# A change to a kernel

A Trainium2 kernel in raw Bass. Each change is traced through the code before it is run; then its result is given, and at the end why.

## The inputs

From the reference program:

~~~python
kernel_name = 'mk_dlrm_tower_d1_rec_r8_039e06'
~~~

The reference program's inputs, by name, type and shape:

~~~text
dense_ctx: float32 [512, 16]
ids: int32 [512, 32]
tbl_0: float32 [125000, 64]
tbl_1: float32 [1000, 64]
tbl_2: float32 [1250, 64]
tbl_3: float32 [125000, 64]
tbl_4: float32 [12500, 64]
tbl_5: float32 [1000, 64]
tbl_6: float32 [1000, 64]
tbl_7: float32 [1250, 64]
tbl_8: float32 [12500, 64]
tbl_9: float32 [1250, 64]
tbl_10: float32 [1250, 64]
tbl_11: float32 [125000, 64]
tbl_12: float32 [1250, 64]
tbl_13: float32 [1250, 64]
tbl_14: float32 [1000, 64]
tbl_15: float32 [1250, 64]
tbl_16: float32 [12500, 64]
tbl_17: float32 [1000, 64]
tbl_18: float32 [1000, 64]
tbl_19: float32 [1250, 64]
tbl_20: float32 [1000, 64]
tbl_21: float32 [12500, 64]
tbl_22: float32 [1250, 64]
tbl_23: float32 [12500, 64]
tbl_24: float32 [12500, 64]
tbl_25: float32 [1250, 64]
tbl_26: float32 [1250, 64]
tbl_27: float32 [1000, 64]
tbl_28: float32 [12500, 64]
tbl_29: float32 [1250, 64]
tbl_30: float32 [1250, 64]
tbl_31: float32 [1000, 64]
W_top1: float32 [272, 512]
b_top1: float32 [512]
W_top2: float32 [512, 256]
b_top2: float32 [256]
W_top3: float32 [256, 1]
L0_rec_W0: float32 [128, 1024]
L0_rec_b0: float32 [128]
L0_rec_W1: float32 [128, 4096]
L0_rec_b1: float32 [128]
~~~

## The kernel

This version passes the check below. Lines that stand in the diff are not repeated here, as marked.

~~~python
from contextlib import ExitStack
import numpy as np
import concourse.bass as bass
from concourse import mybir
B, F, DE, H = 512, 32, 64, 128
P = 128
# ... lines 7 to 47 stand in the diff
    with ExitStack() as ctx:
        def sb(name, shape, dt=f32):
# ... lines 50 to 95 stand in the diff
        b64 = sb("b64", [P, 2])
        bt1s, bt2s, wt3s = sb("bt1s", [P, 4]), sb("bt2s", [P, 2]), sb("wt3s", [P, 2])
        psum = ctx.enter_context(nc.psum_tensor("psum", [P, 8, 512], f32))
        bank = [psum[:, i, :] for i in range(8)]
        ids_in, cross_in, near_in, small_in = sem("ids_in"), sem("cross_in"), sem("near_in"), sem("small_in")
        w1_in = [sem(f"w1_in{i}") for i in range(4)]
        w0z_in, mlp_in = sem("w0z_in"), sem("mlp_in")
        id_zero, id_done = sem("id_zero"), sem("id_done")
        gathered = [sem(f"gathered{i}") for i in range(NQ)]
# ... lines 105 to 136 stand in the diff
            sp.dma_start(idx[:, :, :], ids).then_inc(ids_in, 16)
            sp.dma_start(CROSS, cross_a).then_inc(cross_in, 16)
            sp.dma_start(CROSS_B, cross_b).then_inc(cross_in, 16)
# ... lines 140 to 162 stand in the diff
        @block.gpsimd
        def _(pool):
            pool.memset(ident[:, :], 0.0).then_inc(id_zero, 1)
            pool.wait_ge(id_zero, 1)
            pool.affine_select(out=ident[:, :], in_=ident[:, :], compare_op=ALU.not_equal, fill=1.0, base=0,
                               pattern=[[-1, P]], channel_multiplier=1).then_inc(id_done, 1)
            pool.wait_ge(ids_in, 16)
            for c in range(NC):
                if c >= 2:
                    pool.wait_ge(wrapped, c - 1)
                for f in range(F):
                    if c and f % 8 == 0:
                        pool.wait_ge(gathered[f // 8], 128 * c)
                    if c >= 2 and f % 4 == 0:
                        pool.wait_ge(x_mm, NG * (c - 2) + f // 4 + 1)
                    pool.indirect_dma_start(
                        out=XG[:, c % 2, f, :], out_offset=None, in_=tables[f],
                        in_offset=bass.IndirectOffsetOnAxis(ap=idx[:, c, f:f + 1], axis=0),
                    ).then_inc(gathered[f // 8], 16)
        @block.vector
        def _(dve):
# ... lines 184 to 234 stand in the diff
                v.tensor_copy(in_main(at, [[2 * XW, BP], [NS + F, 2], [1, NS]]),
                              in_main(at + HF, [[2 * XW, BP], [NS, 2], [1, NS]])).then_inc(xt_full, 1)
                dve.wait_ge(xt_full, c + 1)
            def products(c, k):
# ... lines 239 to 267 stand in the diff
                    products(c + 1, 0)
            for k in (1, 3):
                dve.wait_ge(h1_mm, k + 1)
                v.tensor_scalar(H1[:, k, :], bank[k], bt1s[:, k:k + 1], 0.0, ALU.add, ALU.max).then_inc(h1_ev, 1)
            dve.wait_ge(h2_mm, 2)
            v.tensor_scalar(H2[:, 1, :], bank[5], bt2s[:, 1:2], 0.0, ALU.add, ALU.max).then_inc(h2_ev, 1)
        @block.scalar
        def _(act):
# ... lines 276 to 282 stand in the diff
                act.dma_start(dst, src).then_inc(small_in, 16)
            for m in range(F):
                act.wait_ge(v_mm, m + 1)
# ... lines 286 to 296 stand in the diff
                xt = XT[:, c % 2]
                at = NS + 4 * g
                copy(xt[0:64, :, at:at + 4], src[0:64, 0:BP, :])
                n = 4 if g < NG - 1 else 3
                last = copy(xt[64:128, :, at + 1:at + 1 + n], src[64:128, BP:P, 0:n])
# ... lines 302 to 350 stand in the diff
            act.wait_ge(h2_mm, 1)
            a.activation(H2[:, 0, :], bank[4], ACT.Relu, bias=bt2s[:, 0:1]).then_inc(h2_ev, 1)
            act.wait_ge(y_mm, 1)
            copy(Y[:, :], bank[6][0:1, :]).then_inc(y_ev, 1)
        @block.tensor
        def _(pe):
            mm, transpose = nc.tensor.matmul, nc.tensor.transpose
            for n in range(2 * F):
                m = n % F
                if n == 0:
# ... lines 361 to 383 stand in the diff
                if g % 2 and g < 7:
                    pe.wait_ge(gathered[g // 2 + 1], 128 * (c + 1))
                if g == 7:
                    pe.wait_ge(wrapped, c + 1)
                if (use := ("x", c, g)) in pair_before:
                    pe.wait_ge(*pair_out[pair_before[use]])
                for i in range(4):
                    last = transpose(bank[pair_bank[use]][:, i * P:(i + 1) * P],
                                     XG[:, c % 2, 4 * g + i:4 * g + i + 2, :].rearrange("p f d -> p (f d)"), ident[:, :])
                last.then_inc(x_mm, 1)
# ... lines 394 to 479 stand in the diff
                mm(bank[k], WT1[:, 1, cols], ZT[:, 1, :], start=False, stop=False)
                mm(bank[k], WT1C[:, cols], CTX[:, :], start=False, stop=True).then_inc(h1_mm, 1)
            pe.wait_ge(h1_ev, 4)
            for n in range(2):
                for k in range(4):
                    last = mm(bank[4 + n], WT2[:, k, n * P:(n + 1) * P], H1[:, k, :], start=k == 0, stop=k == 3)
                last.then_inc(h2_mm, 1)
            pe.wait_ge(h2_ev, 2)
            for k in range(2):
                last = mm(bank[6][0:1, :], wt3s[:, k:k + 1], H2[:, k, :], start=k == 0, stop=k == 1)
            last.then_inc(y_mm, 1)
def kernel(**inputs):
    import concourse.bacc as bacc
    from concourse.bass_utils import run_bass_kernel_spmd
# ... lines 494 to 509 stand in the diff
        "b0": a["L0_rec_b0"].reshape(H, 1), "b1": a["L0_rec_b1"].reshape(H, 1),
        "ctxt": a["dense_ctx"].T, "wt1": a["W_top1"], "bt1": a["b_top1"].reshape(4, P).T,
        "wt2": a["W_top2"], "bt2": a["b_top2"].reshape(2, P).T, "wt3": a["W_top3"].reshape(2, P).T,
    }
    arrays = {n: np.ascontiguousarray(x) for n, x in arrays.items()}
    nc = bacc.Bacc("TRN2", target_bir_lowering=False, num_devices=1)
    d = {n: nc.dram_tensor(f"in_{n}", x.shape, mybir.dt.from_np(x.dtype), kind="ExternalInput").ap()
         for n, x in arrays.items()}
    out = nc.dram_tensor("out", (B, 1), mybir.dt.float32, kind="ExternalOutput").ap()
    build(nc, d["ids"], [d[f"tbl_{f}"] for f in range(F)], d["near_a"], d["near_b"], d["cross_a"], d["cross_b"],
          d["w1t"], d["w0z"], d["b0"], d["b1"], d["ctxt"], d["wt1"], d["bt1"], d["wt2"], d["bt2"], d["wt3"], out)
    r = run_bass_kernel_spmd(nc, [{f"in_{n}": x for n, x in arrays.items()}], core_ids=[0])
    return r.results[0]["out"]
~~~

## The check

Each version is built for the chip and then run in the instruction-level simulator with its race detector on. The run must end, and the outputs must be finite and agree with the reference within bounds. A version can fail by a data race, a semaphore race, a deadlock, NaN or inf, wrong values, a read of memory that it has not written, or a refusal by the build. The simulator fills memory that was never written with NaN and refuses most reads of bytes that still belong to an earlier tile.

## Change 1, to the kernel above

~~~diff
--- before.py
+++ after.py
@@ -7,41 +7,39 @@
 NC = B // P
 HF = F // 2
 NS = HF // 2
-NN = 2 * (NS * HF + NS)
 NX = HF * HF
-NL = NN + 1
+NBK = 2 * NS
+BW = HF + 4
+NP = NBK * BW
+NQ = 4
+CW = NP // NQ
+TB = HF + 1
+NT = NBK // NQ * TB
+NN = NT + 1
 BP = P // 2
 KB = 4
 NK = BP // KB
-CL = 2 * P
-CX = CL + F
-NP = CX + F
 XW = HF + NS
 PPS = 3
 F1, F2 = 512, 256
 DC = 16
-NQ = 4
 NG = 8
-XK = 7
-NDT = F // 2 + 2
+NDT = (NN + 3) // 4
+DK = 9
 def bank_uses():
-    pair, seven = [("x", 0, g) for g in range(NG)], []
+    uses = [("x", 0, g) for g in range(NG)]
     for c in range(NC):
         for k in range(NK):
-            d = [("d", 0, n) for n in range(3 * k, 3 * k + 3)] if c == 0 and 3 * k < NDT else []
-            pair += d[:1]
-            if k:
-                pair.append(("t", c, k - 1))
-                seven.append(("t2", c, k - 1))
-            pair += d[1:]
-            if c < NC - 1 and XK <= k < XK + NG:
-                pair.append(("x", c + 1, k - XK))
-        pair.append(("t", c, NK - 1))
-        seven.append(("t2", c, NK - 1))
-        if c:
-            seven.append(("z0", c - 1, 0))
-    seven.append(("z0", NC - 1, 0))
-    return pair, {u: n for n, u in enumerate(seven)}
+            if c == 0:
+                uses += [("d", 0, n) for n in coefficient_groups(k)]
+            if c < NC - 1 and k % 2:
+                uses.append(("x", c + 1, k // 2))
+    return uses
+def coefficient_groups(k):
+    if k < DK:
+        return range(0)
+    first = 2 * (k - DK)
+    return range(first, NDT if k == NK - 1 else first + 2)
 def build(nc, ids, tables, near_a, near_b, cross_a, cross_b, w1t, w0z, b0, b1, ctxt, wt1, bt1, wt2, bt2, wt3, out):
     f32, i32 = mybir.dt.float32, mybir.dt.int32
     ALU, ACT = mybir.AluOpType, mybir.ActivationFunctionType
@@ -50,46 +48,38 @@
             return ctx.enter_context(nc.sbuf_tensor(name, shape, dt))
         def sem(name):
             return ctx.enter_context(nc.semaphore(name))
-        xt_n, t_n, t2_n = BP * 2 * XW, 2 * F * P, 2 * F * F
-        T_AT = 2 * xt_n
-        T2_AT = T_AT + 2 * t_n
-        MAIN_N = T2_AT + 2 * t2_n
-        F_AT, W1_AT = T_AT + t_n, T2_AT
-        D_AT = F_AT - F * NL
-        assert F_AT + F * NX <= T2_AT and W1_AT + F * H <= MAIN_N and D_AT >= xt_n
+        xt_n, u_n = BP * 2 * XW, CW * P
+        U_AT = 2 * xt_n
+        D_AT = U_AT + u_n
+        MAIN_N = U_AT + 2 * u_n
         main = sb("main", [P, MAIN_N])
-        XT = main[:, 0:T_AT].rearrange("p (c b m) -> p c b m", c=2, m=2 * XW)
-        T = main[:, T_AT:T2_AT].rearrange("p (c t n b) -> p c t n b", c=2, t=2, b=BP)
-        T2 = main[:, T2_AT:MAIN_N].rearrange("p (c m b) -> p c m b", c=2, b=BP)
-        FX = main[:, F_AT:F_AT + F * NX].rearrange("p (m n) -> p m n", m=F)
-        D = main[:, D_AT:F_AT].rearrange("p (m n) -> p m n", m=F)
-        W1T = main[:, W1_AT:W1_AT + F * H].rearrange("p (m o) -> p m o", m=F)
-        H2 = main[:, 0:2 * B].rearrange("p (k b) -> p k b", k=2)
-        wt = T_AT + t_n
-        WT1 = main[:, wt:wt + 2 * F1].rearrange("p (k n) -> p k n", k=2)
-        WT1C = main[0:DC, wt + 2 * F1:wt + 3 * F1]
-        WT2 = main[:, wt + 3 * F1:wt + 3 * F1 + 4 * F2].rearrange("p (k n) -> p k n", k=4)
+        XT = main[:, 0:U_AT].rearrange("p (c b m) -> p c b m", c=2, m=2 * XW)
+        U = main[:, U_AT:MAIN_N].rearrange("p (c n h b) -> p c n h b", c=2, h=2, b=BP)
+        W1T = main[:, U_AT:U_AT + F * H].rearrange("p (m o) -> p m o", m=F)
+        near_at = U_AT + F * H
+        NEAR, NEAR_B = [main[:, near_at + i * NQ * NN:near_at + (i + 1) * NQ * NN].rearrange("p (q n) -> p q n", q=NQ)
+                        for i in range(2)]
+        cross_at = near_at + 2 * NQ * NN
+        CROSS, CROSS_B = [main[:, cross_at + i * NX:cross_at + (i + 1) * NX] for i in range(2)]
+        assert cross_at + 2 * NX <= D_AT and NN <= CW
+        D = main[:, D_AT:D_AT + NN * P].rearrange("p (n q m) -> p n q m", q=NQ, m=F)
+        coef = sb("coef", [P, NN * H])
+        DT = coef[:, :].rearrange("p (n o) -> p n o", o=H)
+        FX = coef[:, 0:F * NX].rearrange("p (m n) -> p m n", m=F)
         def in_main(at, dims):
             return bass.AP(main[:, 0:1].tensor, at, [[MAIN_N, P]] + dims)
+        def in_fx(at, dims):
+            return bass.AP(coef[:, 0:1].tensor, at, [[NN * H, P]] + dims)
         PP = sb("PP", [P, PPS, KB, NP])
-        U = sb("U", [P, 2, 2 * CL])
-        U2 = sb("U2", [P, 2, 2 * 2 * F])
-        DT = sb("DT", [P, F, 2, H])
-        DLT = sb("DLT", [P, 8, H])
-        GL = sb("GL", [P, 2, 8, BP])
-        GG = sb("GG", [P, 2, 8, BP])
         W0Z = sb("W0Z", [P, 8, H])
         ZT = sb("ZT", [P, 2, B])
         XG = sb("XG", [P, 2, F + 1, DE])
+        WT1, WT1C, WT2 = sb("WT1", [P, 2, F1]), sb("WT1C", [DC, F1]), sb("WT2", [P, 4, F2])
         H1 = XG[:, 0, 0:F, :].rearrange("p f d -> p (f d)").rearrange("p (k b) -> p k b", k=4)
-        DL = GL[:, :, :, :].rearrange("p a m b -> p (a m b)").rearrange("p (m q r) -> p m q r", m=8, q=4)
-        gg = GG[:, :, :, :].rearrange("p a m b -> p (a m b)")
-        NEAR, NEAR_B = gg[:, 0:NN], gg[:, NL:NL + NN]
-        B0_NEAR, NEAR_L = gg[:, NN:NL], gg[:, 0:NL]
-        zt = ZT[:, :, :].rearrange("p z b -> p (z b)")
-        CROSS, CROSS_B = zt[:, 0:NX], zt[:, NX:2 * NX]
+        spent = PP[:, 0:2].rearrange("p s b n -> p (s b n)")
+        H2 = spent[:, 0:2 * B].rearrange("p (k b) -> p k b", k=2)
+        Y = spent[0:1, 2 * B:3 * B]
         CTX = sb("CTX", [DC, B])
-        Y = U[0:1, 0, :]
         ident = sb("ident", [P, P])
         idx = sb("idx", [P, NC, F], i32)
         b0s, b1s = sb("b0s", [P, 1]), sb("b1s", [P, 1])
@@ -105,32 +95,26 @@
         zeroed = sem("zeroed")
         cross_sum, near_sum, b_sum = sem("cross_sum"), sem("near_sum"), sem("b_sum")
         v_mm, v_ev = sem("v_mm"), sem("v_ev")
-        moved, left = sem("moved"), sem("left")
+        moved = sem("moved")
         dt_mm = sem("dt_mm")
         pair_act, pair_dve = sem("pair_act"), sem("pair_dve")
         x_mm = sem("x_mm")
-        b7_ev = sem("b7_ev")
         xt_full, wrapped = sem("xt_full"), sem("wrapped")
-        pp_ready = sem("pp_ready")
+        pp_ready, e_ready = sem("pp_ready"), sem("e_ready")
         t_mm, u_ev = sem("t_mm"), sem("u_ev")
-        tr_mm = sem("tr_mm")
-        g_in = sem("g_in")
-        z1_mm, z1_ev, z0_mm, z0_ev = sem("z1_mm"), sem("z1_ev"), sem("z0_mm"), sem("z0_ev")
+        z_mm, z_ev = sem("z_mm"), sem("z_ev")
         h1_mm, h1_ev, h2_mm, h2_ev = sem("h1_mm"), sem("h1_ev"), sem("h2_mm"), sem("h2_ev")
         y_mm, y_ev, out_done = sem("y_mm"), sem("y_ev"), sem("out_done")
-        pair_uses, use7 = bank_uses()
+        pair_uses = bank_uses()
         pair_bank, pair_out, counts = {}, {}, {pair_act: 0, pair_dve: 0}
         for i, use in enumerate(pair_uses):
-            by = pair_dve if use[0] == "d" and use[2] % 3 != 1 else pair_act
+            by = pair_dve if use[0] == "d" and use[2] % 2 else pair_act
             counts[by] += 1
             pair_bank[use] = 4 + i % 2
             pair_out[use] = by, counts[by]
         pair_before = dict(zip(pair_uses[2:], pair_uses))
         def coefficient_slot(n):
-            if n < F // 2:
-                return DT[:, 2 * n:2 * n + 2, :, :].rearrange("p a b o -> p (a b o)")
-            n -= F // 2
-            return DLT[:, 4 * n:4 * n + 4, :].rearrange("p a o -> p (a o)")
+            return coef[:, 4 * n * H:min(4 * n + 4, NN) * H]
         block = ctx.enter_context(nc.Block())
         @block.sync
         def _(sp):
@@ -140,23 +124,9 @@
             for i in range(4):
                 sp.dma_start(W1T[:, 8 * i:8 * i + 8, :], w1t[:, 8 * i:8 * i + 8, :]).then_inc(w1_in[i], 16)
             sp.dma_start(W0Z[:, :, :], w0z).then_inc(w0z_in, 16)
-            for c in range(NC):
-                sp.wait_ge(b7_ev, use7["t2", c, NK - 1] + 1)
-                if c:
-                    sp.wait_ge(z0_mm, c)
-                else:
-                    sp.wait_ge(dt_mm, NDT)
-                for q in range(4):
-                    for h in range(2):
-                        for dst, r in ((GL, 0), (GG, F)):
-                            sp.dma_start(
-                                dst[32 * q:32 * q + 32, h, :, :],
-                                T2[64 * h + r:64 * h + r + F, c % 2, 8 * q:8 * q + 8, :],
-                            ).then_inc(g_in, 16)
-                if c == NC - 1:
-                    sp.dma_start(WT1, wt1[0:2 * P, :].rearrange("(k p) n -> p k n", p=P)).then_inc(mlp_in, 16)
-                    sp.dma_start(WT1C, wt1[2 * P:, :]).then_inc(mlp_in, 16)
-                    sp.dma_start(WT2, wt2.rearrange("(k p) n -> p k n", p=P)).then_inc(mlp_in, 16)
+            sp.dma_start(WT1[:, :, :], wt1[0:2 * P, :].rearrange("(k p) n -> p k n", p=P)).then_inc(mlp_in, 16)
+            sp.dma_start(WT1C[:, :], wt1[2 * P:, :]).then_inc(mlp_in, 16)
+            sp.dma_start(WT2[:, :, :], wt2.rearrange("(k p) n -> p k n", p=P)).then_inc(mlp_in, 16)
             sp.wait_ge(y_ev, 1)
             sp.dma_start(out.rearrange("b o -> o b"), Y[:, :]).then_inc(out_done, 16)
             sp.wait_ge(out_done, 16)
@@ -184,51 +154,55 @@
             v = nc.vector
             dve.wait_ge(cross_in, 32)
             v.tensor_tensor(CROSS, CROSS, CROSS_B, ALU.add).then_inc(cross_sum, 1)
-            v.memset(PP[:, :, :, CL + 2 * NS:CL + 2 * NS + 1], 1.0).then_inc(zeroed, 1)
-            v.memset(PP[:, :, :, CL + 2 * NS + 1:CX], 0.0).then_inc(zeroed, 1)
-            v.memset(DL[:, :, :, 2 * NS + 1:F], 0.0).then_inc(zeroed, 1)
+            ends = PP[:, :, :, :].rearrange("p s b (n w) -> p (s b) n w", w=BW)
+            v.memset(ends[:, :, 0:1, BW - 1], 1.0).then_inc(zeroed, 1)
+            v.memset(ends[:, :, 1:NBK, BW - 1], 0.0).then_inc(zeroed, 1)
+            v.memset(NEAR[:, 1:NQ, NT:NN], 0.0).then_inc(zeroed, 1)
             dve.wait_ge(near_in, 48)
-            tiles, tiles_b = [x[:, 0:CL].rearrange("p (g n) -> p g n", g=2)[:, :, HF:] for x in (NEAR, NEAR_B)]
-            v.tensor_tensor(tiles, tiles, tiles_b, ALU.add).then_inc(near_sum, 1)
-            v.tensor_tensor(NEAR[:, CL:], NEAR[:, CL:], NEAR_B[:, CL:], ALU.add).then_inc(near_sum, 1)
+            for q, n in ((0, HF), (1, 0)):
+                v.tensor_tensor(NEAR[:, q::2, n:NT], NEAR[:, q::2, n:NT], NEAR_B[:, q::2, n:NT], ALU.add).then_inc(near_sum, 1)
             dve.wait_ge(small_in, 96)
             v.tensor_scalar_mul(b64[:, 0:1], b0s[:, :], float(DE)).then_inc(b_sum, 1)
             v.tensor_scalar_mul(b64[:, 1:2], b1s[:, :], float(DE)).then_inc(b_sum, 1)
             def move(half, second):
                 if half == 0:
-                    m0, col, mm, jj, ss = HF, 0, 1, NX + HF, (NX if second else HF)
-                    base = F_AT
+                    m0, mm, jj, ss = HF, 1, NX + HF, (NX if second else HF)
+                    base = 0
                 else:
-                    m0, col, mm, jj, ss = 0, P, HF, NX + 1, (NX if second else 1)
-                    base = F_AT + HF * NX
+                    m0, mm, jj, ss = 0, HF, NX + 1, (NX if second else 1)
+                    base = HF * NX
                 turn = 1 if half else -1
                 for s in range(1 if second else 0, NS + 1):
                     if s == NS:
-                        parts, at = ((0, NS),), D_AT + m0 * NL + CL + half * NS
+                        parts = (0, 4), (4, NS)
                     else:
                         cut = HF - s if half else s
-                        parts, at = ((0, cut), (cut, HF)), D_AT + m0 * NL + col + s * HF
+                        parts = (0, cut), (cut, HF)
                     for j0, j1 in parts:
                         if j1 == j0:
                             continue
-                        d = in_main(at + j0, [[NL, HF], [1, j1 - j0]])
+                        if s == NS:
+                            q, n, step = 2 * half + j0 // 4, HF, TB
+                        else:
+                            q, n, step = 2 * half + s // 4, s % 4 * TB + j0, 1
+                        d = in_main(D_AT + n * P + q * F + m0, [[1, HF], [step * P, j1 - j0]])
                         other = (j0 + turn * s) % HF
                         off = base + j0 * (jj - ss) + other * ss
-                        last = v.tensor_tensor(d, d, in_main(off, [[mm, HF], [jj, j1 - j0]]), ALU.add)
-                last.then_inc(moved, 1)
+                        last = v.tensor_tensor(d, d, in_fx(off, [[mm, HF], [jj, j1 - j0]]), ALU.add)
+                        if (s, j1) == (NS, NS):
+                            last.then_inc(moved, 1)
+                        yield
+            def moves(half):
+                yield from move(half, False)
+                dve.wait_ge(moved, 3 - 2 * half)
+                yield from move(half, True)
             def wrap_field(c):
                 dve.wait_ge(gathered[0], 128 * (c + 1))
                 v.tensor_copy(XG[:, c % 2, F, :], XG[:, c % 2, 0, :]).then_inc(wrapped, 1)
-            for n, half in enumerate((1, 0)):
-                dve.wait_ge(v_ev, F + HF * (n + 1))
-                move(half, False)
-                dve.wait_ge(moved, 2 * n + 1)
-                move(half, True)
-                if n == 0:
-                    wrap_field(0)
-            dve.wait_ge(moved, 4)
-            v.tensor_copy(DL[:, :, :, 0:2 * NS + 1],
-                          D[:, :, CL:].rearrange("p (q m) r -> p m q r", q=4)).then_inc(left, 1)
+            dve.wait_ge(v_ev, F + HF)
+            for _ in moves(1):
+                pass
+            wrap_field(0)
             def repeat(c):
                 dve.wait_ge(*pair_out["x", c, NG - 1])
                 at = (c % 2) * xt_n
@@ -239,29 +213,32 @@
                 n = NK * c + k
                 if n >= PPS:
                     dve.wait_ge(t_mm, n - PPS + 1)
-                pp = PP[:, n % PPS]
+                pp = PP[:, n % PPS].rearrange("p b (s w) -> p b s w", w=BW)
                 x0 = (c % 2) * xt_n + KB * k * 2 * XW + NS
                 for g in range(2):
                     at = x0 + g * HF
-                    v.tensor_tensor(pp[:, :, g * P:(g + 1) * P].rearrange("p b (s j) -> p b s j", s=NS),
+                    v.tensor_tensor(pp[:, :, g * NS:(g + 1) * NS, 0:HF],
                                     in_main(at, [[2 * XW, KB], [0, NS], [1, HF]]),
                                     in_main(at, [[2 * XW, KB], [2 * g - 1, NS], [1, HF]]), ALU.mult)
-                x = XT[:, c % 2, KB * k:KB * k + KB, NS:NS + F]
-                v.tensor_copy(pp[:, :, CX:NP], x)
-                x = x.rearrange("p b (g m) -> p b g m", g=2)
-                v.tensor_tensor(pp[:, :, CL:CL + 2 * NS].rearrange("p b (g m) -> p b g m", g=2),
+                x = XT[:, c % 2, KB * k:KB * k + KB, NS:NS + F].rearrange("p b (g m) -> p b g m", g=2)
+                v.tensor_tensor(pp[:, :, :, HF].rearrange("p b (g m) -> p b g m", g=2),
                                 x[:, :, :, 0:NS], x[:, :, :, NS:HF], ALU.mult).then_inc(pp_ready, 1)
             repeat(0)
             products(0, 0)
+            rest = moves(0)
+            dve.wait_ge(v_ev, 2 * F)
             for c in range(NC):
                 for k in range(1, NK):
                     products(c, k)
                     if c == 0:
-                        for n in range(3 * k - 3, min(3 * k, NDT)):
+                        for _ in range(4):
+                            next(rest, None)
+                        for n in coefficient_groups(k):
                             if pair_out["d", 0, n][0] is pair_dve:
                                 dve.wait_ge(dt_mm, n + 1)
-                                v.tensor_copy(coefficient_slot(n), bank[pair_bank["d", 0, n]]).then_inc(pair_dve, 1)
-                    if k == XK + NG - 2 and c < NC - 1:
+                                slot = coefficient_slot(n)
+                                v.tensor_copy(slot, bank[pair_bank["d", 0, n]][:, 0:slot.shape[1]]).then_inc(pair_dve, 1)
+                    if k == NK - 2 and c < NC - 1:
                         wrap_field(c + 1)
                 if c < NC - 1:
                     repeat(c + 1)
@@ -276,7 +253,7 @@
             a = nc.scalar
             def copy(dst, src):
                 return a.activation(dst, src, ACT.Copy)
-            for dst, src in ((NEAR, near_a), (NEAR_B, near_b), (B0_NEAR, b0)):
+            for dst, src in ((NEAR[:, :, 0:NT], near_a), (NEAR_B[:, :, 0:NT], near_b), (NEAR[:, 0, NT:NN], b0)):
                 act.dma_start(dst, src).then_inc(near_in, 16)
             for dst, src in ((b0s[:, :], b0), (b1s[:, :], b1), (bt1s[:, :], bt1), (bt2s[:, :], bt2),
                              (wt3s[:, :], wt3), (CTX[:, :], ctxt)):
@@ -286,11 +263,13 @@
                 copy(FX[:, m, :], bank[m % 4][:, 0:NX]).then_inc(v_ev, 1)
             for m in range(F):
                 act.wait_ge(v_mm, F + m + 1)
-                copy(D[:, m, :], bank[m % 4][:, 0:NL]).then_inc(v_ev, 1)
+                copy(D[:, :, :, m].rearrange("p n q -> p q n"),
+                     bank[m % 4][:, 0:NQ * NN].rearrange("p (q n) -> p q n", q=NQ)).then_inc(v_ev, 1)
             def dt_out(n):
                 if pair_out["d", 0, n][0] is pair_act:
                     act.wait_ge(dt_mm, n + 1)
-                    copy(coefficient_slot(n), bank[pair_bank["d", 0, n]]).then_inc(pair_act, 1)
+                    slot = coefficient_slot(n)
+                    copy(slot, bank[pair_bank["d", 0, n]][:, 0:slot.shape[1]]).then_inc(pair_act, 1)
             def x_out(c, g):
                 act.wait_ge(x_mm, NG * c + g + 1)
                 src = bank[pair_bank["x", c, g]].rearrange("p (m b) -> p b m", m=4)
@@ -302,49 +281,49 @@
                 if n == 3:
                     last = copy(xt[64:128, :, NS:NS + 1], src[64:128, BP:P, 3:4])
                 last.then_inc(pair_act, 1)
+            def e_columns(n):
+                c, k = divmod(n, NK)
+                act.wait_ge(*pair_out["x", c, NG - 1])
+                if n >= PPS:
+                    act.wait_ge(t_mm, n - PPS + 1)
+                copy(PP[:, n % PPS].rearrange("p b (s w) -> p b s w", w=BW)[:, :, :, HF + 1:HF + 3],
+                     XT[:, c % 2, KB * k:KB * k + KB, NS:NS + F].rearrange("p b (s w) -> p b s w", w=2)).then_inc(e_ready, 1)
             for g in range(NG):
                 x_out(0, g)
+            e_columns(0)
+            e_columns(1)
             act.wait_ge(b_sum, 2)
-            def moments_out(n):
+            def moments_out(c, k):
+                n = NK * c + k
                 act.wait_ge(t_mm, n + 1)
-                if n >= 2:
-                    act.wait_ge(tr_mm, n - 1)
-                src = psum[:, 2 * (n % 2):2 * (n % 2) + 2, :]
-                copy(U[:, n % 2, :].rearrange("p (q n) -> p q n", q=2), src[:, :, 0:CL])
-                copy(U2[:, n % 2, :].rearrange("p (q n) -> p q n", q=2), src[:, :, CL:NP]).then_inc(u_ev, 1)
-            def transposed_out(c, k):
-                n = NK * c + k
-                act.wait_ge(tr_mm, n + 1)
-                if k == 0 and c == 0:
-                    act.wait_ge(moved, 4)
-                if k == 0 and c >= 2:
-                    act.wait_ge(g_in, 256 * (c - 1))
-                src = bank[pair_bank["t", c, k]].rearrange("p (h t i m) -> p h t m i", h=2, t=2, i=KB)
-                for h in range(2):
-                    last = copy(T[:, (c + 1) % 2, :, F * h:F * h + F, KB * k:KB * k + KB], src[:, h])
-                last.then_inc(pair_act, 1)
-                copy(T2[:, c % 2, :, KB * k:KB * k + KB], bank[7][:, 0:P].rearrange("p (i m) -> p m i", i=KB)).then_inc(b7_ev, 1)
-            def z1_out(c):
-                act.wait_ge(z1_mm, c + 1)
-                a.activation(ZT[:, 1, P * c:P * c + P], bank[6][:, 0:P], ACT.Identity, bias=b64[:, 1:2]).then_inc(z1_ev, 1)
-            def z0_out(c):
-                act.wait_ge(z0_mm, c + 1)
-                a.activation(ZT[:, 0, P * c:P * c + P], bank[7][:, 0:P], ACT.Identity, bias=b64[:, 0:1]).then_inc(b7_ev, 1)
+                if c == 1 and k == 0:
+                    act.wait_ge(dt_mm, NDT)
+                if c >= 2 and k == 0:
+                    act.wait_ge(z_mm, c - 1)
+                copy(U[:, c % 2, :, :, KB * k:KB * k + KB].rearrange("p n h i -> p h n i"),
+                     psum[:, 2 * (n % 2):2 * (n % 2) + 2, 0:KB * CW].rearrange("p h (i n) -> p h n i", i=KB)).then_inc(u_ev, 1)
+            def z_out(c):
+                act.wait_ge(z_mm, c + 1)
+                cols = slice(c % 2 * P, c % 2 * P + P)
+                a.activation(ZT[:, 1, P * c:P * c + P], bank[6][:, cols], ACT.Identity, bias=b64[:, 1:2]).then_inc(z_ev, 1)
+                a.activation(ZT[:, 0, P * c:P * c + P], bank[7][:, cols], ACT.Identity, bias=b64[:, 0:1]).then_inc(z_ev, 1)
             for c in range(NC):
                 for k in range(NK):
-                    moments_out(NK * c + k)
-                    if k:
-                        transposed_out(c, k - 1)
-                    if c == 0 and 3 * k < NDT:
-                        dt_out(3 * k + 1)
-                    if c < NC - 1 and XK <= k < XK + NG:
-                        x_out(c + 1, k - XK)
-                transposed_out(c, NK - 1)
-                if c:
-                    z1_out(c - 1)
-                    z0_out(c - 1)
-            z1_out(NC - 1)
-            z0_out(NC - 1)
+                    moments_out(c, k)
+                    if c == 0:
+                        for n in coefficient_groups(k):
+                            dt_out(n)
+                    if c < NC - 1 and k % 2:
+                        x_out(c + 1, k // 2)
+                    if c < NC - 1 and k == NK - 1:
+                        e_columns(NK * c + k + 1)
+                        e_columns(NK * c + k + 2)
+                    elif k < NK - 2:
+                        e_columns(NK * c + k + 2)
+                    if c >= 2 and k == 0:
+                        z_out(c - 2)
+            z_out(NC - 2)
+            z_out(NC - 1)
             for k in (0, 2):
                 act.wait_ge(h1_mm, k + 1)
                 a.activation(H1[:, k, :], bank[k], ACT.Relu, bias=bt1s[:, k:k + 1]).then_inc(h1_ev, 1)
@@ -361,23 +340,21 @@
                     pe.wait_ge(cross_sum, 1)
                 if n == F:
                     pe.wait_ge(near_sum, 2)
+                    pe.wait_ge(zeroed, 3)
                 if n < F and m % 8 == 0:
                     pe.wait_ge(w1_in[m // 8], 16)
                 if n >= 4:
                     pe.wait_ge(v_ev, n - 3)
-                cols, pairs = (NX, CROSS) if n < F else (NL, NEAR_L)
+                cols, pairs = (NX, CROSS) if n < F else (NQ * NN, NEAR.rearrange("p q n -> p (q n)"))
                 mm(bank[m % 4][:, 0:cols], W1T[:, m, :], pairs, start=True, stop=True).then_inc(v_mm, 1)
             def coefficients(n):
                 pe.wait_ge(*pair_out[pair_before["d", 0, n]])
+                if n == 0:
+                    pe.wait_ge(moved, 4)
                 to = bank[pair_bank["d", 0, n]]
-                for i in range(4):
-                    src = D[:, 2 * n + i // 2, (i % 2) * P:(i % 2) * P + P] if n < 16 else \
-                        DL[:, 4 * (n - 16) + i, :, :].rearrange("p q r -> p (q r)")
-                    last = transpose(to[:, i * P:(i + 1) * P], src, ident[:, :])
+                for i in range(min(4, NN - 4 * n)):
+                    last = transpose(to[:, i * P:(i + 1) * P], D[:, 4 * n + i].rearrange("p q m -> p (q m)"), ident[:, :])
                 last.then_inc(dt_mm, 1)
-            def bank7(*use):
-                if use7[use]:
-                    pe.wait_ge(b7_ev, use7[use])
             def x_group(c, g):
                 if g == 0:
                     pe.wait_ge(gathered[0], 128 * (c + 1))
@@ -394,86 +371,59 @@
             pe.wait_ge(id_done, 1)
             for g in range(NG):
                 x_group(0, g)
-            pe.wait_ge(left, 1)
-            pe.wait_ge(zeroed, 3)
             def moments(c, k):
                 n = NK * c + k
                 pe.wait_ge(pp_ready, n + 1)
+                pe.wait_ge(e_ready, n + 1)
                 if n == 0:
                     pe.wait_ge(v_ev, 2 * F)
                 if n >= 2:
                     pe.wait_ge(u_ev, n - 1)
                 for i in range(KB):
-                    for h in range(2):
-                        lo = BP * h
-                        last = mm(bank[2 * (n % 2) + h][F * i:F * i + F, 0:NP],
-                                  XT[lo:lo + BP, c % 2, KB * k + i, NS:NS + F], PP[lo:lo + BP, n % PPS, i, :], start=True, stop=True)
+                    for q in range(NQ):
+                        for h in range(2):
+                            lo = BP * h
+                            last = mm(bank[2 * (n % 2) + h][F * q:F * q + F, i * CW:i * CW + CW],
+                                      XT[lo:lo + BP, c % 2, KB * k + i, NS:NS + F],
+                                      PP[lo:lo + BP, n % PPS, i, q * CW:q * CW + CW], start=True, stop=True)
                 last.then_inc(t_mm, 1)
-            def turn(c, k):
-                n = NK * c + k
-                pe.wait_ge(u_ev, n + 1)
-                use = ("t", c, k)
-                pe.wait_ge(*pair_out[pair_before[use]])
-                for i in range(4):
-                    transpose(bank[pair_bank[use]][:, i * P:(i + 1) * P], U[:, n % 2, i * P:(i + 1) * P], ident[:, :])
-                bank7("t2", c, k)
-                transpose(bank[7][:, 0:P], U2[:, n % 2, :], ident[:, :]).then_inc(tr_mm, 1)
             def contract(c):
-                if c:
-                    pe.wait_ge(z1_ev, c)
-                z = bank[6][:, 0:P].rearrange("p (h b) -> p h b", h=2)
-                pe.wait_ge(*pair_out["t", c, NK - 1])
-                for m in range(F):
-                    for t in range(2):
-                        mm(z, DT[:, m, t, :], T[:, (c + 1) % 2, t].rearrange("p (h m) b -> p h m b", h=2)[:, :, m, :],
-                           start=m == 0 and t == 0, stop=False)
-                        yield
-                pe.wait_ge(g_in, 256 * (c + 1))
-                for m in range(8):
-                    last = mm(z, DLT[:, m, :], GL[:, :, m, :], start=False, stop=m == 7)
-                    if m < 7:
-                        yield
-                last.then_inc(z1_mm, 1)
-                yield
-            def gram(c):
-                bank7("z0", c, 0)
+                if c >= 2:
+                    pe.wait_ge(z_ev, 2 * (c - 1))
+                cols = slice(c % 2 * P, c % 2 * P + P)
+                z1, z0 = bank[6][:, cols], bank[7][:, cols]
+                pe.wait_ge(u_ev, NK * (c + 1))
                 if c == 0:
                     pe.wait_ge(w0z_in, 16)
-                z = bank[7][:, 0:P].rearrange("p (h b) -> p h b", h=2)
-                for m in range(8):
-                    last = mm(z, W0Z[:, m, :], GG[:, :, m, :], start=m == 0, stop=m == 7)
-                last.then_inc(z0_mm, 1)
+                for n in range(8):
+                    mm(z0, W0Z[:, n, :], U[:, c % 2, n // 2 * BW + TB + n % 2].rearrange("p h b -> p (h b)"),
+                       start=n == 0, stop=n == 7)
+                    yield
+                for n in range(NN):
+                    if c == 0 and n % 4 == 0:
+                        pe.wait_ge(*pair_out["d", 0, n // 4])
+                    at = n // TB * BW + n % TB if n < NT else BW - 1
+                    last = mm(z1, DT[:, n, :], U[:, c % 2, at].rearrange("p h b -> p (h b)"), start=n == 0, stop=n == NN - 1)
+                    if n == NN - 1:
+                        last.then_inc(z_mm, 1)
+                    yield
             for c in range(NC):
                 last_chunk = contract(c - 1) if c else iter(())
                 for k in range(NK):
                     moments(c, k)
-                    next(last_chunk, None)
-                    next(last_chunk, None)
-                    mine = range(3 * k, 3 * k + 3) if c == 0 and 3 * k < NDT else ()
-                    for n in mine[:1]:
-                        coefficients(n)
-                    if k:
-                        turn(c, k - 1)
-                    for n in mine[1:]:
-                        coefficients(n)
-                    next(last_chunk, None)
-                    next(last_chunk, None)
-                    if c < NC - 1 and XK <= k < XK + NG:
-                        x_group(c + 1, k - XK)
-                next(last_chunk, None)
-                next(last_chunk, None)
-                next(last_chunk, None)
-                turn(c, NK - 1)
+                    for _ in range(4):
+                        next(last_chunk, None)
+                    if c == 0:
+                        for n in coefficient_groups(k):
+                            coefficients(n)
+                    if c < NC - 1 and k % 2:
+                        x_group(c + 1, k // 2)
                 for _ in last_chunk:
                     pass
-                if c:
-                    gram(c - 1)
             for _ in contract(NC - 1):
                 pass
-            gram(NC - 1)
             pe.wait_ge(mlp_in, 48)
-            pe.wait_ge(z1_ev, NC)
-            pe.wait_ge(b7_ev, use7["z0", NC - 1, 0] + 1)
+            pe.wait_ge(z_ev, 2 * NC)
             for k in range(4):
                 cols = slice(k * P, (k + 1) * P)
                 mm(bank[k], WT1[:, 0, cols], ZT[:, 0, :], start=True, stop=False)
@@ -494,16 +444,17 @@
     a = {n: np.asarray(x) for n, x in inputs.items()}
     w0 = a["L0_rec_W0"].reshape(H, F, F)
     i, j = [], []
-    for shifts in (range(NS), range(NS, NS + 1)):
-        for g in range(2):
-            for s in shifts:
-                for n in range(HF if s < NS else NS):
-                    i.append(HF * g + n)
-                    j.append(HF * g + (n + (s if g else -s)) % HF)
+    for q in range(NQ):
+        g = q // 2
+        for block in range(4):
+            s = 4 * (q % 2) + block
+            for n, shift in [(n, s) for n in range(HF)] + [(s, NS)]:
+                i.append(HF * g + n)
+                j.append(HF * g + (n + (shift if g else -shift)) % HF)
     arrays = {
         "ids": a["ids"].reshape(NC, P, F).transpose(1, 0, 2),
         **{f"tbl_{f}": a[f"tbl_{f}"] for f in range(F)},
-        "near_a": w0[:, i, j], "near_b": w0[:, j, i],
+        "near_a": w0[:, i, j].reshape(H, NQ, NT), "near_b": w0[:, j, i].reshape(H, NQ, NT),
         "cross_a": w0[:, :HF, HF:].reshape(H, NX), "cross_b": w0[:, HF:, :HF].transpose(0, 2, 1).reshape(H, NX),
         "w1t": a["L0_rec_W1"].reshape(H, F, H).transpose(2, 1, 0),
         "w0z": w0.reshape(H, F, 4, 8).transpose(2, 1, 3, 0).reshape(P, 8, H),
~~~

### Trace

1. The diff, in order.
 - Constants: NBK=16, BW=20, NP=320, NQ=4, CW=80, TB=17, NT=68, NN=69, NDT=18, DK=9. `bank_uses` now lists only banks 4 and 5.
 - Buffers: `U` (2x80x128) and `D` in `main`, `coef` holding both FX and DT, W1T/NEAR/CROSS under U slot 0, own WT1/WT1C/WT2, H2 and Y in PP.
 - Semaphores: `left`, `b7_ev`, `tr_mm`, `g_in`, `z1_*` and `z0_*` go; `e_ready`, `z_mm` and `z_ev` come.
 - SP: the GL/GG DMAs go.
 - DVE: NEAR sums, generator moves, PP blocks, coefficient copies.
 - ACT: `e_columns`, a direct U copy, `z_out`.
 - PE: quarter moments, `contract` on halves of banks 6 and 7.
 - Host: pair order.

2. Space. `main` is 26624 words = 106496 B, `coef` 35328, PP 15360, W0Z and ZT 8192, XG 16896, WT 10240, and CTX, ident and idx about 3072. The total is near 195.7 kB against about 208 KiB usable, so it fits. cross_at+2*NX = 10792+512 = 11304 <= 16384. FX 8192 <= 8832. D 8832 <= 10240.

3. Index mapping. Host column block*17+n holds shift s=4*(q%2)+block, and slot 16 holds (s,NS). `move` uses q=2*half+s//4, n=s%4*17+j0; for s=8, n=16 with step 17 over j 0..3 and 4..7. These match. PP block g*8+s has products at 0..15, the half-shift product at 16, e at 17 and 18, and the constant at 19. `contract` reads n//17*20+n%17, and 19 for the last; block 0 alone holds 1.0. For z0, block 4q+n//2 with w=n%2 gives x[8q+n], as W0Z is laid out. Values agree.

4. Are NEAR's bytes all written before PE reads 276 columns? near_a fills 0:68 of each q, b0 fills column 68 of q=0, the memset fills column 68 of q 1..3; `near_sum` 2 and `zeroed` 3 are waited on at n==F. Even q skips its first 16 columns (the s=0 diagonal) in the doubling. Closed.

5. Could DT overwrite FX too early? Moves for half 0 take 17+16=33 steps; four per k from k=1 finish at k=9, before DVE waits on `dt_mm` there. PE has `pe.wait_ge(moved, 4)` at group 0, and every slot copy waits on `dt_mm`. `moved` reaches 1,2 for half 1 and 3,4 for half 0, and the waits 1 and 3 fit. The groups are 0..1 at k=9 up to 12..17 at k=15, 18 in all; the last copies 128 columns. Closed.

6. U slots. Slot 0 over W1T: ACT waits on t_mm 1 and on v_mm 64. Slot 1 over D: `act.wait_ge(dt_mm, NDT)`. Reuse at c=2: `act.wait_ge(z_mm, c - 1)` = 1, after contract(0). Each copy pairs [P,2,80,4] on both sides. Closed.

7. `e_columns`. Calls 0 and 1 precede the loop, k<14 issues n+2, and k=15 issues the next two; for c=3 the last is 63. PE waits on `e_ready` n+1. Slot reuse waits on t_mm n-2. DVE products write columns 0..16 of the same slot while ACT writes 17 and 18: disjoint bytes. No cycle: PE's moments(k) needs ACT iteration k-2, which needs PE work of k-2 or earlier.

8. Moments banks. Row halves h=0 and h=1 go to banks 2*(n%2)+h, so the two row tiles use different banks, as the Trainium skill's PSUM page demands. Four quarters land in quadrants q, columns i*80 to 320. Evacuation is guarded by `u_ev` n-1. Closed.

9. H2 and Y over PP 0 and 1: written only after `h2_mm` or `y_mm`, which follow all moments on PE. `mlp_in` 48 has three DMAs. Closed.

10. Banks 6 and 7. The old code waited `pe.wait_ge(z1_ev, c)` before each contract for bank 6, and ran bank 7 through `b7_ev`. Now `if c >= 2: pe.wait_ge(z_ev, 2 * (c - 1))` and `cols = slice(c % 2 * P, ...)`. Is PE kept off a bank while ACT reads it? contract(1) runs in PE's c=2 and has no z_ev wait, only u_ev 32. It writes bank 7 columns 128:256 and then bank 6 columns 128:256. ACT's `z_out(0)` is issued in c=2, k=0, after moments_out(2,0), and waits only on z_mm 1. It reads columns 0:128 of banks 6 and 7. Does anything order them? PE's next waits in that stretch are u_ev and e_ready 34, 35, which ACT raises before or independently of `z_out(0)`. Nothing forces z_ev 2 before contract(1).

11. Same at the end: contract(3) waits for z_ev 4, meaning z_out(0) and z_out(1). `z_out(2)` waits for z_mm 3, when PE has just finished contract(2) and moves on to contract(3), whose first eight matmuls write bank 7. z_out(2) reads bank 6, then bank 7, with no order against them.

12. Do disjoint columns save it? The byte ranges differ (columns 0:128 against 128:256), so values survive in a byte view, and start=True clears only bits of a group already finished. But the Trainium skill's PSUM page says a TensorE write and a ScalarE read on one bank and quadrant collide even at disjoint columns, and asks for semaphores by bank. Both accesses span all four quadrants. The hazard stands.

13. Weighing: arithmetic, space, counts and waits elsewhere close. The one fault found is bank 6/7 sharing between PE's contract and ACT's `z_out`, unordered at c=2 and again at c=3 and the tail. It would be met as a PSUM bank conflict; a detector that sees only bytes would let it through, which leaves some chance of a pass. Forecast: a data race of the bank-conflict kind.

Verdict before the run: it fails with a data race (chance of passing: 35 in 100).

### Result

The version failed with a data race.

~~~text
PsumBankConflict: PSUM bank conflict (core 0): Activation READ(psum) and the earlier PE WRITE(psum) both use PSUM bank 7, partitions 0-31, and nothing orders them: the earlier instruction is PE instruction #1366 and engine Activation is only synchronized with PE instructions through #1362.
Prior Instruction I-3076 :  PE Matmult out=[dt.float32@psum_set+3712:[[4096, 128], [1, 128]]] in=[dt.float32@main_set+21248:[[26624, 128], [1, 128]], dt.float32@W0Z_set+384:[[1024, 128], [1, 128]]] start_tensor_calc=False stop_tensor_calc=False tile_size=(128, 128) tile_position=(0, 0) 
Current Instruction I-1273 : ACT Activation out=[dt.float32@ZT_set:[[1024, 128], [1, 128]]] in=[dt.float32@psum_set+3584:[[4096, 128], [1, 128]], dt.float32@b64_set:[[2, 128], [1, 1]], 1, 0] func=ActivationFunctionType.Identity  update:S[z_ev]++1
~~~

## Trying a fix

Step 10 found this fault: PE #1366 is the `n == 3` z0 matmul of `contract(1)`, at bank 7 column 128, and I-1273 is the ZT[0] read of `z_out(0)`. The `contract` wait must cover every earlier `z_out`, which also closes step 11's case.

~~~diff
--- before.py
+++ after.py
@@ -389,6 +389,6 @@
                 last.then_inc(t_mm, 1)
             def contract(c):
-                if c >= 2:
-                    pe.wait_ge(z_ev, 2 * (c - 1))
+                if c:
+                    pe.wait_ge(z_ev, 2 * c)
                 cols = slice(c % 2 * P, c % 2 * P + P)
                 z1, z0 = bank[6][:, cols], bank[7][:, cols]
~~~

The waits become `z_ev` 2, 4 and 6 before contracts 1, 2 and 3, so both reads of the preceding `z_out` end before PE touches banks 6 and 7. Deadlock is the new risk. `z_out(0)` and `z_out(1)` need only `moments(c, 0)`, already issued, and an earlier `z_mm`; `z_out(2)` needs `z_mm` 3 and finished moments. No cycle appears. A wrong value that the stop hid remains possible, since no output was compared. Chance of passing: 88 in 100.

The patched version passed the check.

The pass confirms that `pe.wait_ge(z_ev, 2 * c)` orders these accesses without deadlock, though not on a chip. It cures the fault and adds no order that the bank rule does not ask for. It gives up the overlap of a contraction with `z_out` of the previous chunk, so the column halves no longer allow it. In the cause, "the ZT[0] read" is wrong: I-1273 reads bank 7 and writes `ZT`.

## Why change 1 failed

Between two engines, PSUM must be guarded by bank and quadrant, not by bytes. The Trainium skill's PSUM page says that a TensorE write and a ScalarE read on one bank and quadrant collide on the chip even at disjoint columns, so a chip can be harmed too (not run). Before the change, `pe.wait_ge(z1_ev, c)` protected bank 6, and `bank7("t2", c, k)` and `bank7("z0", c, 0)` protected bank 7.

The trace in hindsight. The forecast before the change's run was right. Steps 10 and 12 decided it: no `z_ev` wait guards `contract(1)`, and disjoint columns do not excuse a shared bank. The result settles step 13's doubt whether the check sees banks or bytes.

Step 7 is false in "PE's moments(k) needs ACT iteration k-2": for k=0 of a later chunk, `e_columns(NK * c + k + 1)` is issued in ACT's iteration k=15, the one just before, which waits for PE's `t_mm` of that iteration. There is still no cycle.

Step 10 is false in "before each contract": the old wait stood under `if c:`, so `contract(0)` had none.

The failing run stopped before the later overlaps of steps 11 and 13. The patched version's wait removes them too.

To carry over. When a change double-buffers matmul results as column halves of one PSUM bank and loosens the wait on the evacuation, check order per bank and quadrant, because a TensorE write beside a ScalarE read on one bank and quadrant is a collision even at disjoint columns.
